# A change to a kernel

A Trainium2 kernel in raw Bass. Each change is traced through the code before it is run; then its result is given, and at the end why.

## The inputs

From the reference program:

~~~python
kernel_name = 'mk_gnn_resnorm_d1_gnn_r32_ecaa13'
_drawn_inputs = setup_inputs
def setup_inputs(seed: int=0):
    np.random.seed(seed)
    _w = jnp.asarray
    def _rec_inputs():
        import jax
        import jax.numpy as jnp
        _gk = jax.random.key(seed)
        x = -7.329e-05 + 0.9999 * jax.random.normal(jax.random.fold_in(_gk, 1), (50000, 512), jnp.float32)
        _s = jax.random.randint(jax.random.fold_in(_gk, 2), (12500,), 0, 50000, jnp.int32)
        _d = jax.random.randint(jax.random.fold_in(_gk, 3), (12500,), 0, 50000, jnp.int32)
        _loop = jnp.arange(50000, dtype=jnp.int32)
        src = jnp.concatenate([_s, _d, _loop])
        dst = jnp.concatenate([_d, _s, _loop])
        _o = jnp.argsort(dst, stable=True)
        src = src[_o]
        dst = dst[_o]
        return (x, src, dst)
    x, src, dst = _rec_inputs()
    def _L0_gnn_setup():
        import jax, jax.numpy as jnp
        import numpy as np
        N = 3125
        E = 25000
        D_IN = 512
        D_OUT = 512
        EPS = 1e-05
        key = jax.random.key(seed)
        k = jax.random.split(key, 7)
        x = jax.random.normal(k[0], (N, D_IN), dtype=jnp.float32)
        edge_index = jax.random.randint(k[1], (2, E), 0, N, dtype=jnp.int64)
        W_l = jax.random.normal(k[2], (D_OUT, D_IN), dtype=jnp.float32) * 0.02
        b_l = jnp.zeros((D_OUT,), dtype=jnp.float32)
        W_r = jax.random.normal(k[3], (D_OUT, D_IN), dtype=jnp.float32) * 0.02
        gamma = jnp.ones((D_OUT,), dtype=jnp.float32)
        beta = jnp.zeros((D_OUT,), dtype=jnp.float32)
        return {'x': x, 'edge_index': edge_index, 'W_l': W_l, 'b_l': b_l, 'W_r': W_r, 'gamma': gamma, 'beta': beta}
    _L0_gnn_all = _L0_gnn_setup()
    _L0_gnn_in = {k: v for k, v in _L0_gnn_all.items() if k in ('W_l', 'b_l', 'W_r', 'gamma', 'beta')}
    del _L0_gnn_all
    return {'x': x, 'src': src, 'dst': dst, 'L0_gnn_W_l': _L0_gnn_in['W_l'], 'L0_gnn_b_l': _L0_gnn_in['b_l'], 'L0_gnn_W_r': _L0_gnn_in['W_r'], 'L0_gnn_gamma': _L0_gnn_in['gamma'], 'L0_gnn_beta': _L0_gnn_in['beta']}
def setup_inputs(seed=0):
    import zlib
    import numpy as np
    out = dict(_drawn_inputs(seed))
    spreads = {'L0_gnn_b_l': (0.0, 0.1), 'L0_gnn_gamma': (1.0, 0.2), 'L0_gnn_beta': (0.0, 0.1)}
    factors = {}
    for name, (base, spread) in spreads.items():
        noise = np.random.default_rng([zlib.crc32(name.encode()), seed]).standard_normal(out[name].shape)
        drawn = base * np.exp(spread * noise) if base else spread * noise
        out[name] = jnp.asarray(drawn.astype(out[name].dtype))
    for name, factor in factors.items():
        out[name] = (out[name] * factor).astype(out[name].dtype)
    return out
~~~

## The kernel

This version passes the check below. Parts that the changes do not touch are left out, as marked.

~~~python
from contextlib import ExitStack
import concourse.bass as bass
from concourse import mybir
ALU = mybir.AluOpType
ACT = mybir.ActivationFunctionType
AX = mybir.AxisListType
F32 = mybir.dt.float32
F32R = mybir.dt.float32r
BF16 = mybir.dt.bfloat16
I32 = mybir.dt.int32
U32 = mybir.dt.uint32
P = 128
TG = 5
GR = TG * P
PW = 2 * P
WIN = 10
# ... lines 17 to 22 left out
BEHIND = 1
# ... lines 24 to 28 left out
NB2 = 9
# ... lines 30 to 33 left out
):
    N, D = x.shape
    E = src.shape[0]
    KC = D // P
    G = N // GR
    LAST = N - G * GR
    U = G
    TILES = -(-N // P)
    LAST_ROWS = N - (TILES - 1) * P
    EB = largest_divisor(E, P)
    NB = E // EB
    BP = largest_divisor(NB, P)
    BC = NB // BP
    HALF = WIN // 2 * U
    assert D == KC * P and KC * P == 512 and 0 < LAST <= P and N + 2 * P < EMPTY and HALF <= 512
    assert G % 2 == 0 and (G - FRONT) % 2 == 0 and WIN * EB >= PW and G > FRONT + 8 and FRONT == MIDDLE + 4 and NB2 < G - 2
# ... lines 50 to 52 left out
    h_dram = nc.dram_tensor("h_scratch", (N + 2 * P, D), F32).ap()
    def rows_in(g):
        return LAST if isinstance(g, int) and g == G else P
    def tiles_in(g):
        return 1 if isinstance(g, int) and g == G else TG
    def group_of(t, g):
        if isinstance(g, int) and g == G:
            return t[G * GR:N, :]
        return t[bass.ds(g * GR, GR), :].rearrange("(p t) f -> p t f", t=TG)
    def part_of(tile, g):
        return tile[0:LAST, 0, :] if isinstance(g, int) and g == G else tile
    def stored(g):
        return 8 * (g - g % 2) + 16
    with ExitStack() as ctx:
        def sem(name):
            return ctx.enter_context(nc.semaphore(name))
# ... lines 69 to 74 left out
        ones_ff = sb("ones_ff", [P, P], F32)
# ... lines 76 to 80 left out
        eps_c = sb("eps_c", [P, 1], F32)
        dump = sb("dump", [P, 2], F32)
# ... lines 83 to 92 left out
        h_out = s1("h_out", [P, 2, TG, D], F32)
# ... lines 94 to 118 left out
        before = s0("before", [BP, BC, U], BF16)
# ... lines 120 to 145 left out
        acc1 = sr("acc1", [P, TG, D], F32)
        acc2 = sr("acc2", [P, TG, D], F32)
        hs = sr("hs", [P, 2, TG, D], F32)
# ... lines 149 to 165 left out
        e_count = sg("e_count", [P, 1], F32)
        general.close()
        xn = sr("xn", [P, 2, D], F32)
        xf = sr("xf", [P, 2, 2, D], F32)
        xe = sr("xe", [P, D], F32)
        xe_hi = sr("xe_hi", [P, D], F32R)
        xe_lo = sr("xe_lo", [P, D], F32R)
        dd = sr("dd", [P, 2, D], F32)
        zz = sr("zz", [P, 2, 2, D], F32)
        spread = sr("spread", [P, PW], F32R)
        hot = sr("hot", [P, HOTS, P], BF16)
        hotx = sr("hotx", [P, WIN, P], BF16)
# ... lines 178 to 188 stand in the diff
        nm2 = s2("nm2", [P, 4, 8], F32)
        sd2 = s2("sd2", [P, 4, 8], F32)
        rs2 = s2("rs2", [P, 4, 8], F32)
        nr2 = s2("nr2", [P, 4, 8], F32)
        pd = [ps("pd0"), ps("pd1")]
        pe_, px, pz, psl, p6, p7 = (ps(n) for n in ("pe", "px", "pz", "psl", "p6", "p7"))
        banks = [(pe_, px), (pz, psl), (p6, p7)]
        spread_to, turned = (pe_, p6), (px, p7)
        z_to = (pz, px)
        turn = [pe_, px, pz, psl, *pd]
        inverse = [p7[:, 8 * r:8 * r + 8] for r in range(4)]
        s_wl_in, s_wr_in, s_src, s_dst, s_vec = (sem(n) for n in (
            "wl_loaded", "wr_loaded", "src_loaded", "dst_loaded", "vec_loaded"))
        s_pad, s_const, s_pool0 = sem("padding_set"), sem("constants_ready"), sem("pool_step")
        s_wc, s_wch, s_wcl, s_wlh, s_wll = (sem(n) for n in ("wc_summed", "wc_hi", "wc_lo", "wl_hi", "wl_lo"))
        s_pv, s_gv = sem("vector_step"), sem("general_vector_step")
        s_tot, s_base, s_before, s_first, s_pick = (sem(n) for n in (
            "blocks_counted", "blocks_summed", "blocks_before", "first_blocks", "picks_ready"))
        s_cast, s_parts, s_win, s_got = (sem(n) for n in ("parts_cast", "parts_ready", "windows_picked", "windows_copied"))
        s_slot0, s_rank, s_member, s_xrank = (sem(n) for n in (
            "slots_marked", "slots_ranked", "extras_marked", "extras_ranked"))
        s_cov, s_covs, s_flag, s_clear = (sem(n) for n in (
            "edges_covered", "cover_summed", "left_over_ready", "sums_cleared"))
        s_xt = [sem(f"xT_loaded{b}") for b in range(2)]
        s_xh, s_xlp, s_xld = sem("x_hi_ready"), sem("x_lo_by_pool"), sem("x_lo_by_vector")
        s_dm, s_ev = sem("h_summed"), sem("h_copied")
        s_st = [sem(f"h_stored{b}") for b in range(2)]
        s_hot, s_slot, s_ct, s_idx, s_wgt = (sem(n) for n in (
            "one_hots_built", "slots_filled", "slots_copied", "indices_ready", "weights_ready"))
        s_is = sem("index_steps")
        s_gn = [sem(f"rows_gathered{h}") for h in range(2)]
        s_gf = [sem(f"neighbours_gathered{h}") for h in range(2)]
        s_ge = sem("extras_gathered")
        s_go = sem("gather_allowed")
        s_t, s_xeh, s_xel, s_spread = (sem(n) for n in (
            "differences_begun", "extras_hi", "extras_lo", "spread_ready"))
        s_e, s_d, s_x, s_dh, s_dl, s_z, s_ze = (sem(n) for n in (
            "extras_spread", "differences_ready", "differences_transposed", "dT_hi_ready", "dT_lo_ready",
            "z_summed", "z_copied"))
        s_sc = [[sem(f"z_added{h}_{b}") for b in range(2)] for h in range(2)]
        s_sl = [sem(f"h_loaded{b}") for b in range(2)]
        s_sl_end = [sem(f"h_end_loaded{i}") for i in range(3)]
        s_a1, s_sq, s_a2 = sem("sums_taken"), sem("squares_ready"), sem("squares_taken")
        s_fz, s_fzd = sem("dump_cleared"), sem("dump_set")
        s_zero, s_zf, s_blk, s_sle, s_eq, s_er, s_sg, s_ss, s_sp, s_sa, s_scg = (sem(n) for n in (
            "zeros_ready", "general_sums_cleared", "block_free", "edges_loaded", "same_row_steps", "repeats_found",
            "sources_gathered", "sums_gathered", "block_summed", "sums_added", "sums_scattered"))
        s_ml, s_mc, s_mm, s_ms, s_mnext = (sem(n) for n in (
# ... lines 237 to 243 stand in the diff
        s_h2e = sem("h2_end_loaded")
        s_x2 = [sem(f"x2_loaded{i}") for i in range(NB2)]
        s_os = [sem(f"out_stored{i}") for i in range(NB2)]
        s_mul, s_add, s_y, s_nm, s_q2, s_sd, s_rs, s_oa, s_od, s_on = (sem(n) for n in (
            "scaled", "shifted", "y_ready", "mean_ready", "squares2_ready", "deviation_ready", "offset_ready",
            "normalised_by_act", "inverse_ready", "normalised_by_dve"))
        block = ctx.enter_context(nc.Block())
        def lo_by_dve(g):
            return KC * g - KC * MIDDLE + KC + 1
        def turns():
            return range(-EARLY, G + LAG + 1)
        later = [(g, t) for g in range(FRONT, G + 1) for t in range(tiles_in(g))]
# ... lines 256 to 259 left out
                return len(later)
            return TG * EARLY + (len(later) - HELD - TG * EARLY) * (u + 1) // (U - REACH)
        def tiles_at(u):
            return later[tiles_by(u - 1):tiles_by(u)]
        def lows(u, places):
            return lambda place: [g + 1 for i, (later_by, at) in enumerate(places) if at == place
                                  for n, (g, t) in enumerate(tiles_at(u - later_by)) if n == i and t == 2 and g < G]
        def pair_at(u):
            return u if 0 <= u < U else None
        def sums_of(g):
            return h_out[:, g % 2] if isinstance(g, int) and G - 2 <= g < G else hs[:, g % 2]
        def read_back(g):
# ... lines 272 to 277 stand in the diff
            return ((0, 2), (2, TG)) if k == G - 1 else ((0, tiles_in(k)),)
        def scales(k):
            return [(t, t + 1) for t in range(tiles_in(k))] if k < 2 or k >= G - 3 else [(0, tiles_in(k))]
        def scaled(k, t):
            return sum(len(scales(j)) for j in range(k)) + 1 + [a <= t < b for a, b in scales(k)].index(True)
        def means(k, t):
            return sum(tiles_in(j) if fine(j) else 1 for j in range(k)) + 1 + (t if fine(k) else 0)
        def by_vector(k):
            return k in (G - 2, G)
# ... lines 287 to 293 stand in the diff
        def _(sp):
            def load_xT(g):
                b = g % 2 if isinstance(g, int) else None
                sp.dma_start(raw[:, b, :, 0:LAST] if g == G else raw[:, b],
                             xT_part if g == G else xT_whole[g]).then_inc(s_xt[b], 16)
            load_xT(0)
            for s, w, m in ((s_wl_in, wT_l, 0), (s_wr_in, wT_r, 1)):
                sp.dma_start(w_raw[:, m], w.rearrange("(c p) f -> p c f", p=P)).then_inc(s, 16)
            sp.dma_start(src_i[:, :, 0:EB], src.rearrange("(c b p) -> b c p", b=BP, p=EB)).then_inc(s_src, 16)
            wide, lot = EB + 2, BP * EB
            def blocks(first, pattern):
                return bass.AP(dst.tensor, first * EB - 1, [*pattern, [1, wide]])
# ... lines 306 to 316 left out
            for h in range(2):
                sp.dma_start(h_dram[N + h * P:N + h * P + P, :], scale_b[:]).then_inc(s_fzd, 16)
            def after_group(g, b):
                if not isinstance(g, int) or g + 2 <= G:
                    sp.wait_ge(s_dm, TG * g + TG)
                    if isinstance(g, int) and g + 2 == G:
# ... lines 323 to 325 left out
                sp.wait_ge(s_ev, TG * g + tiles_in(g))
                sp.dma_start(group_of(h_dram, g), part_of(h_out[:, b], g)).then_inc(s_st[b], 16)
            for g in range(FRONT):
                after_group(g, g % 2)
            def load_sums(g):
                b = g % 2
                sp.wait_ge(s_st[b], stored(g))
                last = min(g + BEHIND, U - 1)
                for h in range(2):
                    for v in (last - 1, last):
                        sp.wait_ge(s_sc[h][v % 2], 16 * (v // 2) + 16)
                if G - 2 <= g < G:
                    sp.wait_ge(s_st[0], stored(G))
                    sp.wait_ge(s_st[1], stored(G - 1))
                elif g >= 2:
                    sp.wait_ge(s_a2, g - 1 if g < G else G - 3)
# ... lines 342 to 354 stand in the diff
                    load2_x(k)
            sp.wait_ge(s_flag, 1)
            with sp.If(sp.value_load(left_over[0:1, 0:1], min_val=0, max_val=1) > 0):
                with sp.Fori(0, (G - FRONT) // 2 - 1) as q:
                    for b in range(2):
                        after_group(2 * q + (FRONT + b), b)
                for g in range(G - 2, G + 1):
                    after_group(g, g % 2)
                sp.wait_ge(s_zero, 1)
                with sp.Fori(0, TILES - 1) as d:
                    sp.dma_start(sum_dram[bass.ds(d * P, P), :], e_sum[:]).then_inc(s_zf, 16)
                sp.dma_start(sum_dram[N - LAST_ROWS:N, :], e_sum[0:LAST_ROWS, :]).then_inc(s_zf, 16)
                sp.wait_ge(s_zf, 16 * TILES)
                sp.sem_inc(s_blk, 1)
# ... lines 369 to 377 left out
                def mean_tile(d, n):
# ... lines 379 to 383 left out
                    sp.sem_inc(s_mnext, 1)
# ... lines 385 to 389 left out
                sp.wait_ge(s_ev, TG * G + 1)
                def correct(g):
                    sp.dma_start(part_of(hs[:, 0], g), group_of(mean_dram, g)).then_inc(s_c[0], 16)
                    sp.dma_start(part_of(hs[:, 1], g), group_of(x, g)).then_inc(s_c[0], 16)
                    sp.dma_start(part_of(h_out[:, 0], g), group_of(h_dram, g)).then_inc(s_c[0], 16)
                    sp.wait_ge(s_c[6], TG * g + tiles_in(g))
                    sp.dma_start(group_of(h_dram, g), part_of(h_out[:, 0], g)).then_inc(s_c[7], 16)
                    sp.wait_ge(s_c[7], 16 * g + 16)
                    sp.sem_inc(s_mnext, 1)
                    sp.wait_ge(s_c[9], g + 1)
                    sp.sem_inc(s_mnext, 1)
                with sp.Fori(0, G) as g:
# ... lines 402 to 407 stand in the diff
                    for g, t in tiles_at(u):
                        if t == tiles_in(g) - 1:
# ... lines 410 to 416 stand in the diff
                        sp.wait_ge(s_ge, 16 * U)
# ... lines 418 to 424 stand in the diff
            load2(KEPT, NB2 - 1)
            sp.wait_ge(s_bnr, 1)
            load2(NB2 - 1, NB2)
            def store2(k):
                i = k % NB2
                for a, b in pieces(k):
                    if by_vector(k):
                        sp.wait_ge(s_on, 1 + (k == G) * TG + b - 1)
                    else:
                        sp.wait_ge(s_oa, by_act(k) - tiles_in(k) + b)
                    sp.dma_start(piece_of(out, k, a, b), piece(hb[i], k, a, b)).then_inc(s_os[i], 16)
            for k in range(G + 1):
                store2(k)
                if k + NB2 <= G:
# ... lines 439 to 445 stand in the diff
        @block.tensor
        def _(pe):
            def product(g, b, t):
                n, i = rows_in(g), (b + t) % 2
                cols = slice(t * P, t * P + n)
                if t == 0:
                    if isinstance(g, int) and g < MIDDLE:
                        pe.wait_ge(s_xlp, KC * g + KC if g > 0 else 1)
                    else:
                        pe.wait_ge(s_xld, lo_by_dve(g))
                if not isinstance(g, int) or TG * g + t >= 2:
                    pe.wait_ge(s_ev, TG * g + t - 1)
                for kc in range(KC):
                    if isinstance(g, int) and g == 0 and t == 0:
# ... lines 460 to 463 left out
                    pe.matmul(pd[i][0:n, :], hi, wc["hi"][:, kc, :], start=kc == 0, stop=False)
                    pe.matmul(pd[i][0:n, :], hi, wc["lo"][:, kc, :], start=False, stop=False)
                    last = pe.matmul(pd[i][0:n, :], lo, wc["hi"][:, kc, :], start=False, stop=kc == KC - 1)
                last.then_inc(s_dm, 1)
            def sum_blocks():
# ... lines 469 to 471 left out
                for s in range(1, BC):
                    last = pe.matmul(psl[0:BP, s:BC], ones_b[0:BP, 0:BP], tot_b[:, 0:BC - s], start=False, stop=s == BC - 1)
                last.then_inc(s_base, 1)
            def find_first():
                pe.wait_ge(s_before, 1)
                for c in range(BC):
                    last = pe.matmul(p6[:, 0:U], ones_b[0:BP, :], before[:, c, :], start=c == 0, stop=c == BC - 1)
                last.then_inc(s_first, 1)
            def pick_windows(a):
# ... lines 481 to 487 left out
                for j in range(2):
                    for c in range(BC):
                        last = pe.matmul(banks[a % 3][j][0:EB, 0:HALF], part_b[:, a, c, :],
                                         pick[:, c, j * WIN // 2:(j + 1) * WIN // 2, :].rearrange("p w u -> p (w u)"),
                                         start=c == 0, stop=c == BC - 1)
                    last.then_inc(s_win, 1)
            def half(t, j):
                return t[0:EB, j * WIN // 2:(j + 1) * WIN // 2, :].rearrange("p w u -> p (w u)")
            def rank_slots():
                pe.wait_ge(s_slot0, 1)
                pe.wait_ge(s_got, 14)
                for j in range(2):
                    last = pe.matmul(banks[0][j][0:EB, 0:HALF], tri[0:EB, 0:EB], half(b2["slot"], j), start=True, stop=True)
                last.then_inc(s_rank, 1)
            def rank_extras():
                pe.wait_ge(s_member, 1)
                for j in range(2):
                    pe.matmul(banks[1][j][0:EB, 0:HALF], tri[0:EB, 0:EB], half(b2["member"], j), start=True, stop=False)
                    last = pe.matmul(banks[1][j][0:EB, 0:HALF], ones_b[0:EB, 0:EB], half(b2["sofar"], j),
                                     start=False, stop=True)
                last.then_inc(s_xrank, 1)
            def sum_cover():
                pe.wait_ge(s_cov, 1)
                pe.matmul(p6[0:1, 0:1], cov[0:EB, 0:1], ones_ff[0:EB, 0:1], start=True, stop=False)
                pe.matmul(p6[0:1, 0:1], qs[0:BP, :], ones_ff[0:BP, 0:1], start=False, stop=True).then_inc(s_covs, 1)
# ... lines 513 to 520 left out
            for g in range(FRONT):
                for t in range(TG):
                    product(g, g % 2, t)
                    for step in between.get((g, t), ()):
                        step()
            def fill_slots(u):
# ... lines 527 to 532 left out
                for w in range(WIN):
                    last = pe.matmul(psl[:, 16:20], hotx[0:EB, w, :], valsx[0:EB, w, u, :], start=w == 0, stop=w == WIN - 1)
                last.then_inc(s_slot, 1)
# ... lines 536 to 544 left out
            def transpose_difference(u, h):
# ... lines 546 to 550 left out
                for kc in range(KC):
                    last = pe.transpose(turned[h][:, kc * P:(kc + 1) * P], dd[:, h, kc * P:(kc + 1) * P], ident[:])
                last.then_inc(s_x, 1)
            def times_wl(out_bank, n, h=0):
                for kc in range(KC):
# ... lines 556 to 558 left out
                    last = pe.matmul(out_bank[0:n, :], lo, wl["hi"][:, kc, :], start=False, stop=kc == KC - 1)
                return last
# ... lines 561 to 567 left out
            def sum_columns(m, acc, tiles):
                for t in tiles:
                    last = pe.matmul(pd[m][:], ones_ff[:], acc[:, t, :], start=t == 1, stop=t == 0)
                return last
            pe.wait_ge(s_flag, 1)
            with pe.If(pe.value_load(left_over[0:1, 0:1], min_val=0, max_val=1) > 0):
# ... lines 574 to 584 left out
                def correct(g, t):
# ... lines 586 to 588 left out
                    if t > 0 or not isinstance(g, int):
                        pe.wait_ge(s_c[4], TG * g + t)
                    for kc in range(KC):
                        last = pe.transpose(px[:, kc * P:kc * P + n], hs[0:n, 0, t, kc * P:(kc + 1) * P], ident[0:n, 0:n])
                    last.then_inc(s_c[2], 1)
                    pe.wait_ge(s_c[4], TG * g + t + 1)
                    if t > 0 or not isinstance(g, int):
                        pe.wait_ge(s_c[6], TG * g + t)
                    times_wl(pz, n).then_inc(s_c[5], 1)
                pe.wait_ge(s_wll, KC)
                with pe.Fori(0, G) as g:
                    for t in range(TG):
                        correct(g, t)
                correct(G, 0)
# ... lines 603 to 610 stand in the diff
                    def plain(i):
                        for g, t in tiles[i:i + 1]:
                            product(g, g % 2, t)
                    if a is not None:
                        spread_extras(a, 0)
                    plain(0)
                    if a is not None:
                        spread_extras(a, 1)
                    plain(1)
                    if a is not None:
                        transpose_difference(a, 0)
                    plain(2)
                    if a is not None:
                        transpose_difference(a, 1)
                    plain(3)
                    if a is not None:
                        correction(a, 0)
                    plain(4)
                    if u + 2 < U:
                        fill_slots(u + 2)
                    if a is not None:
# ... lines 632 to 648 stand in the diff
                n = LAST if isinstance(g, int) and g == G else GR
                if kc == 0:
                    act.wait_ge(s_xt[b], 8 * (g - b) + 16)
                    if not isinstance(g, int) or g >= 2:
                        act.wait_ge(s_dm, TG * g - TG)
                act.activation(x_hi[:, b, kc, 0:n], raw[:, b, kc, 0:n], ACT.Copy).then_inc(s_xh, 1)
            def copy_h(g, b, t):
                n = rows_in(g)
                act.wait_ge(s_dm, TG * g + t + 1)
                if t == 0 and (not isinstance(g, int) or g >= 2):
                    act.wait_ge(s_st[b], 8 * (g - b))
                act.activation(h_out[0:n, b, t, :], pd[(b + t) % 2][0:n, :], ACT.Copy).then_inc(s_ev, 1)
# ... lines 661 to 675 left out
            for g in range(FRONT):
                for t in range(TG):
# ... lines 678 to 683 left out
                    for a in between.get((g, t), ()):
# ... lines 685 to 691 left out
                act.wait_ge(s_x, 2 * u + h + 1)
                if u > 0:
                    act.wait_ge(s_z, 2 * u + h - 1)
                act.activation(dT_hi[h][:].rearrange("p c r -> p (c r)"), turned[h][:], ACT.Copy).then_inc(s_dh, 1)
            def copy_z(u, h):
                act.wait_ge(s_z, 2 * u + h + 1)
                act.wait_ge(s_wgt, u + 1)
                if u > 1:
                    act.wait_ge(s_sc[h][u % 2], 16 * (u // 2))
                act.activation(zz[:, u % 2, h, :], z_to[h][:], ACT.Copy, scale=wgt[:, u % 4, h:h + 1]).then_inc(s_ze, 1)
            def square(g, t):
# ... lines 703 to 709 stand in the diff
                    for b in range(2):
                        for t in range(TG):
                            copy_h(2 * q + (FRONT + b), b, t)
                            if t < KC:
                                x_high(2 * q + (FRONT + b + 1), 1 - b, t)
                for g in range(G - 2, G + 1):
                    for t in range(tiles_in(g)):
                        copy_h(g, g % 2, t)
                        if t < KC and g < G:
                            x_high(g + 1, (g + 1) % 2, t)
                def correct(g):
                    for t in range(tiles_in(g)):
                        n = rows_in(g)
                        act.wait_ge(s_c[2], TG * g + t + 1)
                        if t > 0 or not isinstance(g, int):
# ... lines 725 to 727 left out
                    act.wait_ge(s_c[6], TG * g + tiles_in(g))
                    act.activation(part_of(hs[:, 1], g), part_of(h_out[:, 0], g), ACT.Square).then_inc(s_c[8], 1)
# ... lines 730 to 732 left out
            with act.Else():
                for u in turns():
# ... lines 735 to 744 left out
                    if sp_ is not None:
                        for t in range(3, tiles_in(sp_)):
                            square(sp_, t)
                    plain(tiles[0:2])
                    if a is not None:
                        difference_high(a, 0)
                    plain(tiles[2:3])
                    if a is not None:
                        difference_high(a, 1)
                    plain(tiles[3:4])
                    if pair_at(u + 1) is not None:
                        extras_high(u + 1)
                    if a is not None:
                        copy_z(a, 0)
                    plain(tiles[4:])
# ... lines 760 to 766 stand in the diff
            def means2(k, a, b):
                n, r = rows_in(k), k % 4
                act.wait_ge(s_y, TG * k + b)
                act.activation(nm2[0:n, r, a:b], sum2[0:n, r, a:b], ACT.Copy, scale=-1.0 / D).then_inc(s_nm, 1)
            def squares2(k):
                i, n = k % NB2, rows_in(k)
                if not fine(k):
                    means2(k, 0, tiles_in(k))
                for t in range(tiles_in(k)):
                    if fine(k):
                        means2(k, t, t + 1)
                    act.wait_ge(s_nm, means(k, t))
                    act.activation(hb[i][0:n, t, :], xb[i][0:n, t, :], ACT.Square, bias=nm2[0:n, k % 4, t:t + 1],
                                   accum_out=ssq2[0:n, k % 4, t:t + 1]).then_inc(s_q2, 1)
                act.wait_ge(s_q2, TG * k + tiles_in(k))
                act.activation(sd2[0:n, k % 4, 0:tiles_in(k)], ssq2[0:n, k % 4, 0:tiles_in(k)], ACT.Sqrt,
                               bias=eps_c[0:n], scale=1.0 / D).then_inc(s_sd, 1)
            def normalise(k):
                i, n = k % NB2, rows_in(k)
                act.wait_ge(s_rs, k + 1)
                for t in range(tiles_in(k)):
                    act.activation(hb[i][0:n, t, :], xb[i][0:n, t, :], ACT.Identity, bias=nr2[0:n, k % 4, t:t + 1],
# ... lines 789 to 794 left out
        def _(dve):
# ... lines 796 to 800 left out
            def x_low(g, b, kc):
                n = LAST if isinstance(g, int) and g == G else GR
# ... lines 803 to 810 left out
            dve.sem_inc(s_xld, 1)
            dve.memset(eps_c[:], EPS)
# ... lines 813 to 821 left out
            for kc in range(KC):
                dve.tensor_tensor(w_raw[:, 1, kc, :], w_raw[:, 0, kc, :], w_raw[:, 1, kc, :], ALU.add).then_inc(s_wc, 1)
# ... lines 824 to 840 left out
            dve.scalar_tensor_tensor(e1["code"][:], e1["loop"][:], 2.0, e1["start"][:], ALU.mult, ALU.add)
            link(dve.scalar_tensor_tensor(e1["bad"][:], e1["unsorted"][:], -float(E), e1["start"][:], ALU.mult, ALU.add))
            link(dve.tensor_reduce(tot[:], e1["slot"][:], AX.X, ALU.add))
            dve.tensor_copy(tot_b[:], tot[:]).then_inc(s_tot, 1)
            link(dve.tensor_tensor(e1["bad"][:], e1["bad"][:], e1["pure"][:], ALU.add))
            dve.tensor_reduce(qs[0:BP], e1["bad"][:], AX.XY, ALU.add)
            dve.tensor_scalar(part_b[:, 0], e1["code"][:], 1.0, None, ALU.add)
# ... lines 848 to 853 left out
            link(dve.tensor_tensor(last_f[:], psl[0:BP, 0:BC], tot[:], ALU.add))
            for c in range(BC):
                last = dve.tensor_scalar(before[:, c, :], d256[0:BP, :], last_f[:, c:c + 1], None, ALU.is_ge)
            last.then_inc(s_before, 1)
# ... lines 858 to 864 left out
            for c in range(BC):
                last = dve.tensor_tensor(pick[:, c], first_s[0:BP].unsqueeze(1).to_broadcast([BP, WIN, U]),
                                         block_id[0:BP, c].unsqueeze(2).to_broadcast([BP, WIN, U]), ALU.is_equal)
            last.then_inc(s_pick, 1)
# ... lines 869 to 880 left out
            link(dve.scalar_tensor_tensor(vb, bhi, 256.0, blo, ALU.mult, ALU.add))
            dve.scalar_tensor_tensor(active, code, 0.5, va, ALU.is_ge, ALU.mult)
            link(dve.tensor_tensor(vb, vb, vd, ALU.add))
            link(dve.tensor_tensor(vb, vb, each(d256_1), ALU.subtract))
            dve.wait_ge(s_got, 14)
            link(dve.scalar_tensor_tensor(va, dhi, 256.0, dlo, ALU.mult, ALU.add))
# ... lines 887 to 889 left out
            link(dve.tensor_tensor(va, active, loop, ALU.add))
# ... lines 891 to 901 left out
            for j in range(2):
                lot = slice(j * WIN // 2, (j + 1) * WIN // 2)
                last = dve.tensor_tensor(srel[:, lot].rearrange("p w u -> p (w u)"), banks[0][j][a, 0:HALF],
                                         vb[:, lot].rearrange("p w u -> p (w u)"), ALU.add)
            link(last)
# ... lines 907 to 911 left out
            link(dve.tensor_scalar(valsx[a, :, :, 1], srel, 1.0, None, ALU.add))
# ... lines 913 to 916 left out
            link(dve.tensor_tensor(va, va, vb, ALU.add))
            link(dve.scalar_tensor_tensor(b2["member"][a], code, 1.0, va, ALU.is_equal, ALU.mult))
            for w in range(1, WIN):
                link(dve.tensor_tensor(b2["sofar"][a, w], b2["sofar"][a, w - 1], b2["member"][a, w - 1], ALU.add))
            dve.sem_inc(s_member, 1)
            dve.tensor_reduce(cov[a, 0:1], seen[a], AX.XY, ALU.add)
            x_lows_of(MIDDLE + 2)
            dve.wait_ge(s_xrank, 1)
            for j in range(2):
                lot = slice(j * WIN // 2, (j + 1) * WIN // 2)
                last = dve.scalar_tensor_tensor(vb[:, lot].rearrange("p w u -> p (w u)"), banks[1][j][a, 0:HALF], 1.0,
                                                b2["member"][a, lot].rearrange("p w u -> p (w u)"), ALU.add, ALU.mult)
            link(last)
# ... lines 930 to 934 left out
            link(dve.tensor_scalar(left_f[0:1, :], p6[0:1, 0:1], -1.0, float(E + N), ALU.mult, ALU.add))
# ... lines 936 to 945 left out
            def indices(u):
# ... lines 947 to 954 left out
                dve.scalar_tensor_tensor(idxf[:], view[:, :, 0:2], 256.0, view[:, :, 2:4], ALU.mult, ALU.add)
                dve.tensor_scalar(ndeg[:, k, :], view[:, 0:2, 4], -1.0, None, ALU.mult)
                link(dve.tensor_tensor(cnt[:], view[:, 0:2, 4], view[:, 0:2, 5], ALU.add), s_is)
                dve.tensor_scalar(gi[:, k, :], idxf[:].rearrange("p a b -> p (a b)"), float(EMPTY), None, ALU.add)
                dve.scalar_tensor_tensor(si[:, k, :], idxf[:, 0:2, 0], float(EMPTY), dump[:], ALU.add, ALU.min).then_inc(s_idx, 1)
# ... lines 960 to 962 left out
            def begin(u, h):
# ... lines 964 to 967 left out
                dve.scalar_tensor_tensor(xf[:, b, h, :], xn[:, h, :], ndeg[:, u % 4, h:h + 1], xf[:, b, h, :],
                                         ALU.mult, ALU.add).then_inc(s_t, 1)
# ... lines 970 to 975 left out
            def difference(u, h):
# ... lines 977 to 980 left out
                dve.tensor_tensor(dd[:, h, :], spread_to[h][:], xf[:, u % 2, h, :], ALU.add).then_inc(s_d, 1)
# ... lines 982 to 987 left out
            def take_sums(g):
                n, t = rows_in(g), tiles_in(g)
                dve.wait_ge(read_back(g), stored(g) if g < G - 2 else 16)
                dve.wait_ge(s_clear, 1)
                if g > 0:
                    dve.wait_ge(s_a1, g)
                dve.tensor_tensor(acc1[0:n, 0:t], acc1[0:n, 0:t], sums_of(g)[0:n, 0:t], ALU.add).then_inc(s_a1, 1)
            def take_squares(g):
                n, t = rows_in(g), tiles_in(g)
                dve.wait_ge(s_sq, TG * g + t)
                if g > 0:
                    dve.wait_ge(s_a2, g)
                dve.tensor_tensor(acc2[0:n, 0:t], acc2[0:n, 0:t], sums_of(g)[0:n, 0:t], ALU.add).then_inc(s_a2, 1)
            dve.wait_ge(s_flag, 1)
            with dve.If(dve.value_load(left_over[0:1, 0:1], min_val=0, max_val=1) > 0):
# ... lines 1003 to 1013 left out
                with dve.Fori(0, NB) as n:
# ... lines 1015 to 1025 left out
                    dve.scalar_tensor_tensor(e_write[a], repeated[a], float(EMPTY), e_dst_f[a], ALU.mult, ALU.add)
                    dve.wait_ge(s_sp, n + 1)
                    dve.wait_ge(s_ss, 16 * n + 16)
                    dve.tensor_tensor(e_sum[a, 0:D], pe_[a, :], e_sum[a, 0:D], ALU.add)
                    dve.tensor_tensor(e_sum[a, D:CW], psl[a, 0:CW - D], e_sum[a, D:CW], ALU.add).then_inc(s_sa, 1)
# ... lines 1031 to 1040 left out
                def correct(g):
                    m, tiles = rows_in(g), tiles_in(g)
                    dve.wait_ge(s_c[0], 48 * g + 48)
                    dve.tensor_tensor(hs[0:m, 0, 0:tiles], hs[0:m, 0, 0:tiles], hs[0:m, 1, 0:tiles],
                                      ALU.subtract).then_inc(s_c[1], 1)
                    for t in range(tiles):
# ... lines 1047 to 1050 left out
                        dve.tensor_tensor(h_out[0:m, 0, t, :], pz[0:m, :], h_out[0:m, 0, t, :], ALU.add).then_inc(s_c[6], 1)
                    dve.wait_ge(s_c[6], TG * g + tiles)
                    dve.tensor_tensor(acc1[0:m, 0:tiles], acc1[0:m, 0:tiles], h_out[0:m, 0, 0:tiles], ALU.add)
                    dve.wait_ge(s_c[8], g + 1)
                    dve.tensor_tensor(acc2[0:m, 0:tiles], acc2[0:m, 0:tiles], hs[0:m, 1, 0:tiles], ALU.add).then_inc(s_c[9], 1)
# ... lines 1056 to 1059 left out
                dve.sem_inc(s_done, 1)
            with dve.Else():
                for u in turns():
# ... lines 1063 to 1085 left out
                    x_lows(3)
                    if u == U + 1:
                        take_squares(sums_at(u - 1))
                    if sums_at(u) is not None:
                        take_sums(sums_at(u))
                    if u == U:
                        take_squares(sums_at(u - 1))
                    if pair_at(u + 1) is not None:
                        extras_low(u + 1)
                        begin(u + 1, 0)
                        begin(u + 1, 1)
                    x_lows(4)
# ... lines 1098 to 1103 stand in the diff
            dve.wait_ge(s_bs, 1)
            dve.wait_ge(s_vec, 48)
            dve.wait_ge(s_b2, 1)
            dve.scalar_tensor_tensor(bn[2], pd[1][:], 1.0 / N, bn[1], ALU.mult, ALU.subtract).then_inc(s_b1, 1)
            dve.wait_ge(s_b1, 1)
            dve.tensor_scalar(bn[2], bn[2], 0.0, None, ALU.max).then_inc(s_b1, 1)
            dve.scalar_tensor_tensor(bn[0], pd[0][:], 1.0 / N, vec_b[:, 0], ALU.mult, ALU.add)
            dve.wait_ge(s_b2, 2)
# ... lines 1112 to 1117 stand in the diff
            def shift(k, t):
                i, n, m = k % NB2, rows_in(k), TG * k + t
                dve.wait_ge(s_mul, scaled(k, t))
                if m >= len(turn):
                    dve.wait_ge(s_y, m - len(turn) + 1)
                dve.tensor_tensor(turn[m % len(turn)][0:n, :], hb[i][0:n, t, :], p6[0:n, :], ALU.add).then_inc(s_add, 1)
            def sum_y(k, t):
                i, n, m = k % NB2, rows_in(k), TG * k + t
                dve.wait_ge(s_add, m + 1)
                dve.scalar_tensor_tensor(xb[i][0:n, t, :], turn[m % len(turn)][0:n, :], 0.0, xb[i][0:n, t, :],
                                         ALU.max, ALU.add, accum_out=sum2[0:n, k % 4, t:t + 1]).then_inc(s_y, 1)
            def invert(k):
                n, r, t = rows_in(k), k % 4, tiles_in(k)
# ... lines 1131 to 1135 left out
            def normalise(k):
                i, n = k % NB2, rows_in(k)
                dve.wait_ge(s_rs, k + 1)
                for t in range(tiles_in(k)):
                    dve.tensor_scalar(hb[i][0:n, t, :], xb[i][0:n, t, :], nm2[0:n, k % 4, t:t + 1], rs2[0:n, k % 4, t:t + 1],
                                      ALU.add, ALU.mult).then_inc(s_on, 1)
            for k in range(G + 1):
                tiles = tiles_in(k)
                dve.wait_ge(s_x2[k % NB2], 16 * (k // NB2) + 16)
# ... lines 1145 to 1161 left out
        def _(pool):
# ... lines 1163 to 1166 left out
            pool.memset(ones_ff[:], 1.0)
# ... lines 1168 to 1180 left out
            number(dump[:], [[P, 2]], N, 1).then_inc(s_const, 1)
            def x_low(g, b, kc):
                n = LAST if isinstance(g, int) and g == G else GR
# ... lines 1184 to 1199 left out
            pool.memset(acc1[:], 0.0)
            pool.memset(acc2[:], 0.0).then_inc(s_clear, 1)
# ... lines 1202 to 1206 left out
            with pool.If(left > 0):
# ... lines 1208 to 1211 left out
                with pool.Fori(0, NB) as n:
                    pool.wait_ge(s_sle, 48 * n + 48)
                    pool.sem_inc(s_go, 1)
# ... lines 1215 to 1217 left out
                    pool.sem_inc(s_go, 1)
                    indexed(e_sum[0:EB, :], sum_dram[:, :], N, e_write[0:EB, :], scatter=True).then_inc(s_scg, 16)
                    pool.wait_ge(s_scg, 16 * n + 16)
                    pool.sem_inc(s_blk, 1)
            with pool.Else():
# ... lines 1223 to 1239 left out
                def add_z(u, h):
# ... lines 1241 to 1248 left out
                            pool.wait_ge(s_st[g % 2], stored(g))
                    by = bass.IndirectOffsetOnAxis(ap=si[:, u % 4, h:h + 1], axis=0)
                    pool.indirect_dma_start(out=h_dram[:, :], out_offset=by, in_=zz[:, u % 2, h, :], in_offset=None,
                                            bounds_check=N + 2 * P - 1, oob_is_err=True,
                                            compute_op=ALU.add).then_inc(s_sc[h][u % 2], 16)
                for u in turns():
                    p = pair_at(u)
                    if pair_at(u + 1) is not None:
                        gather(u + 1, 0)
                        gather(u + 1, 1)
                    if pair_at(u - 1) is not None:
# ... lines 1260 to 1270 stand in the diff
                                       scale_b[0:n].unsqueeze(1).to_broadcast([n, b - a, D]), ALU.mult).then_inc(s_mul, 1)
def kernel(**inputs):
    import numpy as np
    import concourse.bacc as bacc
    from concourse.bass_utils import run_bass_kernel_spmd
    x = inputs["x"]
    n, d = x.shape
    whole = n // GR * GR
    arrays = {
        "x": x,
        "xT_whole": x[:whole].reshape(n // GR, P, TG, d // P, P).transpose(0, 4, 3, 2, 1),
# ... lines 1282 to 1298 left out
~~~

## The check

Each version is built for the chip and then run in the instruction-level simulator with its race detector on. The run must end, and the outputs must be finite and agree with the reference within bounds. A version can fail by a data race, a semaphore race, a deadlock, NaN or inf, wrong values, a read of memory that it has not written, or a refusal by the build. The simulator fills memory that was never written with NaN and refuses most reads of bytes that still belong to an earlier tile. The race detector takes semaphore waits and drains, with what follows from them, as order. Queue order serves between TensorE's matmuls and transposes, except in the row-tile case below; on another engine it does not order a compute instruction's write after an earlier compute instruction's read, whatever the distance. It also counts as data races, when nothing orders them, two engines on one PSUM bank and 32-partition quadrant, reads included; two matmuls from different row tiles of one tiling mode into one bank and quadrant; and two Pool instructions in which different Q7 cores both read or both write the same 16 partitions, the cores being counted from each operand's start partition. A wait on an engine's compute instruction covers its earlier compute instructions. Most reads of SBUF or PSUM bytes last written under another tensor's name are refused, padding included.

## Change 1, to the kernel above

~~~diff
--- before.py
+++ after.py
@@ -178,11 +178,10 @@
         right.close()
         one.close()
         s2 = allocator(ctx)
-        EARLY2, KEPT = 2, 6
+        THERE, EARLY2, KEPT = 2, 3, 7
         hx = s2("hx", [P, NB2, 2, TG, D], F32)
-        places = (0, 1, 3, 4, 5, 6, 2, 7, 8)
-        hb = [hx[:, i, 0] for i in places]
-        xb = [hx[:, i, 1] for i in places]
+        hb = [h_out[:, (G - 2) % 2], h_out[:, (G - 1) % 2], hx[:, 1, 0], *(hx[:, i, 0] for i in range(3, NB2))]
+        xb = [hx[:, 0, 0], hx[:, 0, 1], hx[:, 1, 1], *(hx[:, i, 1] for i in range(3, NB2))]
         bn = [hb[NB2 - 1][:, i, :] for i in range(5)]
         sum2 = s2("sum2", [P, 4, 8], F32)
         ssq2 = s2("ssq2", [P, 4, 8], F32)
@@ -237,7 +236,8 @@
             "sums_loaded", "mean_steps", "means_ready", "means_stored", "means_written"))
         s_c = [sem(f"general_{n}") for n in ("loaded", "difference", "transposed", "hi", "lo", "product", "added",
                                              "stored", "squared", "taken")]
-        s_sqs = sem("last_squares_summed")
+        s_q0, s_sqs = sem("first_squares_summed"), sem("last_squares_summed")
+        s_fold, s_b0, s_scale = sem("sums_folded"), sem("first_columns_summed"), sem("scale_ready")
         s_done, s_bs, s_b1, s_b2, s_bnr = (sem(n) for n in (
             "phase_one_done", "columns_summed", "bn_vector", "bn_scalar", "bn_ready"))
         s_h2 = [sem(f"h2_loaded{i}") for i in range(NB2)]
@@ -272,6 +272,13 @@
             return s_sl_end[g - G + 2] if isinstance(g, int) and g >= G - 2 else s_sl[g % 2]
         def sums_at(u):
             return u - LAG if 0 <= u - LAG <= G else None
+        def squares_of(g):
+            return {G - 2: hs[:, (G - 1) % 2], G - 1: acc2}.get(g, sums_of(g)) if isinstance(g, int) else sums_of(g)
+        def group_at(k):
+            return k + (G - THERE if k < THERE else -THERE if k < G else 0)
+        def loads_of(k):
+            i = k % NB2
+            return 16 * (k // NB2) + (0 if i < THERE else 16)
         def fine(k):
             return k < 1 or k >= G - 1
         def pieces(k):
@@ -287,7 +294,7 @@
         def by_act(k):
             return sum(tiles_in(j) for j in range(k + 1) if not by_vector(j))
         def piece_of(t, k, a, b):
-            return group_of(t, k)[:, a:b, :] if k < G else group_of(t, k)
+            return group_of(t, group_at(k))[:, a:b, :] if k < G else group_of(t, k)
         def piece(tile, k, a, b):
             return tile[:, a:b, :] if k < G else part_of(tile, k)
         @block.sync
@@ -342,13 +349,15 @@
                 sp.dma_start(part_of(sums_of(g), g), group_of(h_dram, g)).then_inc(read_back(g), 16)
             def load2_h(k):
                 i = k % NB2
+                if k < THERE:
+                    return
                 if k >= NB2:
                     sp.wait_ge(s_os[i], 16 * (k // NB2))
                 for a, b in pieces(k):
                     sp.dma_start(piece(hb[i], k, a, b), piece_of(h_dram, k, a, b)).then_inc(s_h2[i] if a == 0 else s_h2e, 16)
             def load2_x(k):
                 i = k % NB2
-                sp.dma_start(part_of(xb[i], k), group_of(x, k)).then_inc(s_x2[i], 16)
+                sp.dma_start(part_of(xb[i], k), group_of(x, group_at(k))).then_inc(s_x2[i], 16)
             def load2(first, end):
                 for k in range(first, end):
                     load2_h(k)
@@ -402,6 +411,8 @@
                     correct(g)
                 correct(G)
                 sp.wait_ge(s_done, 1)
+                for k in range(THERE):
+                    sp.dma_start(hb[k], group_of(h_dram, group_at(k))).then_inc(read_back(group_at(k)), 16)
                 load2(0, KEPT)
             with sp.Else():
                 for u in turns():
@@ -410,7 +421,7 @@
                             after_group(g, g % 2)
                     if u == U - REACH:
                         sp.wait_ge(s_dm, TG * G + 1)
-                        load2(0, 1)
+                        load2(0, THERE)
                     if sums_at(u + 1) is not None:
                         load_sums(sums_at(u + 1))
                     if u == U - 1:
@@ -418,7 +429,7 @@
                         for h in range(2):
                             sp.wait_ge(s_gn[h], 16 * U)
                             sp.wait_ge(s_gf[h], 16 * U)
-                        load2(1, EARLY2)
+                        load2(THERE, EARLY2)
                 sp.wait_ge(s_z, 2 * U)
                 load2(EARLY2, KEPT)
             sp.wait_ge(s_done, 1)
@@ -439,7 +450,7 @@
                     load2_x(k + NB2)
                 if k >= 1 and k - 1 + NB2 < G:
                     load2_h(k - 1 + NB2)
-                if k == G - NB2 + 4:
+                if k == G - NB2 + 6:
                     load2_h(G)
             for i in range(NB2):
                 sp.wait_ge(s_os[i], 16 * sum(len(pieces(k)) for k in range(i, G + 1, NB2)))
@@ -603,8 +614,7 @@
                 pe.wait_ge(s_done, 1)
                 for m, acc in enumerate((acc1, acc2)):
                     sum_columns(m, acc, range(1, TG))
-                    last = sum_columns(m, acc, (0,))
-                last.then_inc(s_bs, 1)
+                    sum_columns(m, acc, (0,)).then_inc((s_b0, s_bs)[m], 1)
             with pe.Else():
                 for u in turns():
                     a, tiles = pair_at(u), tiles_at(u)
@@ -632,17 +642,24 @@
                         correction(a, 1)
                 pe.wait_ge(s_a2, G - 2)
                 for t in range(TG):
-                    pe.matmul(pd[1][:], ones_ff[:], acc2[:, t, :], start=t == 0, stop=False)
-                for g in range(G - 2, G + 1):
+                    last = pe.matmul(pd[1][:], ones_ff[:], acc2[:, t, :], start=t == 0, stop=False)
+                last.then_inc(s_q0, 1)
+                def last_squares(g, t):
                     n = rows_in(g)
-                    for t in range(tiles_in(g)):
-                        pe.wait_ge(s_sq, TG * g + t + 1)
-                        last = pe.matmul(pd[1][:], ones_ff[0:n, :], sums_of(g)[0:n, t, :], start=False, stop=g == G)
+                    return pe.matmul(pd[1][:], ones_ff[0:n, :], squares_of(g)[0:n, t, :], start=False, stop=g == G)
+                for t in range(TG):
+                    pe.wait_ge(s_sq, TG * (G - 2) + t + 1)
+                    last_squares(G - 2, t)
+                pe.wait_ge(s_fold, 3)
+                pe.matmul(pd[0][:], ones_ff[:], acc1[:, 0, :], start=True, stop=True).then_inc(s_b0, 1)
+                pe.wait_ge(s_sq, TG * (G - 1) + TG)
+                last_squares(G - 1, TG - 1)
+                pe.wait_ge(s_fold, 5)
+                last_squares(G - 1, 0)
+                pe.wait_ge(s_sq, TG * G + 1)
+                last = last_squares(G, 0)
                 last.then_inc(s_sqs, 1)
-                pe.wait_ge(s_a1, G)
-                sum_columns(0, acc1, range(1, TG))
-                pe.wait_ge(s_a1, G + 1)
-                sum_columns(0, acc1, (0,)).then_inc(s_bs, 1)
+                pe.sem_inc(s_bs, 1)
         @block.scalar
         def _(act):
             def x_high(g, b, kc):
@@ -703,7 +720,9 @@
                 n = rows_in(g)
                 if t == 0:
                     act.wait_ge(s_a1, g + 1)
-                act.activation(sums_of(g)[0:n, t, :], sums_of(g)[0:n, t, :], ACT.Square).then_inc(s_sq, 1)
+                    if g == G - 2:
+                        act.wait_ge(s_q0, 1)
+                act.activation(squares_of(g)[0:n, t, :], sums_of(g)[0:n, t, :], ACT.Square).then_inc(s_sq, 1)
             act.wait_ge(s_flag, 1)
             with act.If(act.value_load(left_over[0:1, 0:1], min_val=0, max_val=1) > 0):
                 with act.Fori(0, (G - FRONT) // 2 - 1) as q:
@@ -760,7 +779,8 @@
                     if s is not None:
                         for t in range(min(3, tiles_in(s))):
                             square(s, t)
-            act.wait_ge(s_bs, 1)
+            act.activation(dump[:, 0:1], eps_c[:], ACT.Sqrt)
+            act.wait_ge(s_b0, 1)
             act.activation(bn[1], pd[0][:], ACT.Square, scale=1.0 / N).then_inc(s_b2, 1)
             act.wait_ge(s_b1, 2)
             act.activation(bn[3], bn[2], ACT.Sqrt, bias=eps_c[:]).then_inc(s_b2, 1)
@@ -1098,6 +1118,16 @@
                     if 0 <= u + 2 < U:
                         indices(u + 2)
                 dve.wait_ge(s_a1, G + 1)
+                dve.tensor_tensor(acc1[:, 0:2], acc1[:, 0:2], acc1[:, 2:4], ALU.add).then_inc(s_fold, 1)
+                dve.wait_ge(s_fold, 1)
+                dve.tensor_tensor(acc1[:, 0], acc1[:, 0], acc1[:, 1], ALU.add).then_inc(s_fold, 1)
+                dve.wait_ge(s_fold, 2)
+                dve.tensor_tensor(acc1[:, 0], acc1[:, 0], acc1[:, 4], ALU.add).then_inc(s_fold, 1)
+                squares = squares_of(G - 1)
+                dve.wait_ge(s_sq, TG * (G - 1) + 4)
+                dve.tensor_tensor(squares[:, 0:2], squares[:, 0:2], squares[:, 2:4], ALU.add).then_inc(s_fold, 1)
+                dve.wait_ge(s_fold, 4)
+                dve.tensor_tensor(squares[:, 0], squares[:, 0], squares[:, 1], ALU.add).then_inc(s_fold, 1)
                 dve.wait_ge(s_a2, G - 2)
                 dve.wait_ge(s_sqs, 1)
                 dve.sem_inc(s_done, 1)
@@ -1112,6 +1142,7 @@
             link(dve.reciprocal(bn[4], bn[3]))
             dve.tensor_tensor(bn[1], vec_b[:, 0], bn[0], ALU.subtract)
             link(dve.tensor_tensor(scale_b[:], bn[4], vec_b[:, 1], ALU.mult))
+            dve.sem_inc(s_scale, 1)
             link(dve.tensor_tensor(bn[1], bn[1], scale_b[:], ALU.mult))
             link(dve.tensor_tensor(p6[:], bn[1], vec_b[:, 2], ALU.add))
             dve.sem_inc(s_bnr, 1)
@@ -1260,11 +1291,14 @@
                         add_z(u - 1, 1)
                     if p is not None:
                         add_z(p, 0)
-            pool.wait_ge(s_bnr, 1)
+            pool.wait_ge(s_scale, 1)
             for k in range(G + 1):
                 i, n = k % NB2, rows_in(k)
                 for j, (a, b) in enumerate(scales(k)):
-                    pool.wait_ge(s_h2[i], 16 * (k // NB2) + 16)
+                    if k < THERE:
+                        pool.wait_ge(read_back(group_at(k)), 16)
+                    else:
+                        pool.wait_ge(s_h2[i], loads_of(k))
                     if any(0 < p[0] < b for p in pieces(k)):
                         pool.wait_ge(s_h2e, 16)
                     pool.tensor_tensor(hb[i][0:n, a:b], hb[i][0:n, a:b],
~~~

### Trace

1. Hunks in order.
- Buffers: THERE=2, EARLY2 2→3, KEPT 6→7. `hb[0:2]` become the halves of `h_out`, `xb[0:2]` the halves of `hx[:,0]`, slot k=2 is `hx[:,1]`, and `hx[:,2]` is unused.
- Semaphores: `s_q0, s_fold, s_b0, s_scale` are new.
- Helpers: `squares_of`, `group_at`, `loads_of`; `piece_of` maps the group.
- SP: `load2_h` skips k<2, `load2_x` maps the group, the general branch loads `hb[0:2]`, load ranges change, and the tail load moves to k=G-3.
- PE: general column sums raise `s_b0` then `s_bs`; the fast tail is reordered on pd[0], pd[1].
- ACT: squares go to `squares_of`; a Sqrt into `dump`; the wait moves from `s_bs` to `s_b0`.
- DVE: folds of acc1 and of acc2, and `s_scale`.
- Pool: starts on `s_scale`, waits `read_back` for k<2, else `loads_of`.

2. Numbers: N=50000, GR=640, G=U=78, LAST=80, NB2=9. `group_at`: 0→76, 1→77, 2→0, 40→38, 77→75, 78→78. That is a permutation, and `rows_in`/`tiles_in` differ only at 78, which maps to itself. x, h and out all use it, so no group is lost or doubled.

3. Where does `h_out` lie against `hx`? `h_out` is 2·5·512·4 = 20480 B, one `hx` slot. It is freed by `one.close()` or an earlier close before `hx`, as far as printed. The earlier `places` put slot 2 at index 6, loaded after `s_done`, while slots 0, 1, 3..6 were loaded while groups 76 and 77 still sat in `h_out`. So `h_out` misses those slots. Slots 7 and 8 are needed by others (step 8), which leaves slot 2. The new lists use slots 0, 1, 3..8 and `h_out` under its own name, so no byte is read under a foreign name.

4. Early loads. At U-REACH, `load2(0, THERE)` writes only `hx[:,0,0]` and `hx[:,0,1]`, the bytes that k=0 took there before. At U-1, k=2 fills `hx[:,1]`; after `s_z`, k=3..6 fill slots 3..6; after `s_done`, k=7 fills slot 7; after `s_bnr`, k=8. Each slot keeps its former release point. h of groups 0..4 is read after SP has passed earlier `load_sums` waits on `s_sc`, as groups 1..5 were.

5. Does `h_out` still hold h when Pool scales it? ACT squares of 76 now go to `hs[:,1]`, of 77 to `acc2`, so `h_out` is not overwritten. `load_sums(76)` waits for adds of v=76 and 77, so the values are final. Pool writes in place after `s_scale`, which follows `s_done`, `s_sqs`, and so all squares and `take_sums`. Its `read_back` wait of 16 is met by one load in either branch.

6. ACT writing `hs[:,1]`: group 75's squares there are read by `take_squares(75)`. PE waits `s_a2` ≥ 76, raises `s_q0`, and ACT waits it at g=76. Could this lock? The printed PE turns need ACT only for pairs up to 77 and later tiles. With `take_squares` at u=U+1 being group 75, LAG is 3, and group 76's squares begin at turn 79. `take_squares(75)` precedes `take_sums(76)` on DVE in that turn, and ACT's last squares of 75 precede `square(76, 0)`. No cycle. `hs[:,1]` gets no later load, since 77 goes to `h_out`; `load_sums(78)` goes to `hs[:,0]`, after `s_a2` ≥ 75. The write of `acc2` for 77 is also after `s_q0`, so PE has read the old `acc2`.

7. Folds: acc1 tiles 0+2, 1+3, then 0+1, then +4, each with a wait between; PE reads tile 0 at `s_fold` 3. For 77, `s_sq` ≥ 389 covers tiles 0..3 while ACT writes tile 4, disjoint; `s_fold` 5 leaves tiles 0..3 in tile 0. PE adds tile 4 at 390, tile 0 at fold 5, and group 78 at 391. Nothing is counted twice. All `s_fold` increments come from DVE in order. pd[1] has one start; pd[0]'s start is in another bank, so it clears none of pd[1]'s bits, which the Trainium skill ties to bank and quadrant.

8. Does ACT write `bn[1]` too early? It now follows `s_b0`, not the end of all sums. `bn[1]` is `hx[:,8,0,1,:]`. `acc1`, `acc2`, `hs` total 40960 B, live to `s_sqs`, and so missed slots 0, 1, 3..6 before; they lie in slots 7, 8 and above. At `s_b0` PE has finished acc1 tile 0 and all of `hs[:,1]` (76 comes before the pd[0] product). Still live are `acc2` and `hs[:,0]` tile 0. The tensors `xn`, `xf`, `zz` and the rest, over 34 KB, come later on `sr` and cannot fit above `hx`, so `sr` must grow downward: acc1 on top, then acc2, hs. If acc1 ended exactly at the end of `hx`, `bn[1]` would be `acc2[:,1]` and would race with fold 5. If the three lie at least 4096 B higher, it falls in the tail of `hs[:,1]`, which is finished. The sizes that fix the shift are left out, so neither is proved; moving 76 into `hs[:,1]` fits the safe layout.

9. PSUM: ACT reads pd[0] while PE writes pd[1], another bank. DVE reads pd[1] after `s_sqs`, and pd[0] after `s_b2`. `pe.sem_inc(s_bs)` is a sequencer step, which the Trainium skill warns is no completion signal, but DVE has already waited `s_sqs`, raised by the last matmul itself.

10. `dump` and `eps_c`: ACT has waited `s_a1` ≥ 79, later on DVE than the last `indices` read of `dump` and the `eps_c` memset. Nothing printed reads `dump` afterwards. In the general branch the `s_c` chain with DVE gives the order.

11. Pool counts: k=9, i=0: one load, 16. k=77, i=5: loads 5, 14, ..., 77 give nine, 144, plus `s_h2e`. k=78, i=6: nine, 144. `scale_b` is linked before `sem_inc(s_scale)`; DVE only reads it afterwards, and Pool touches no p6.

12. Tail: `load2_h(78)` at k=75 waits `s_os[6]` ≥ 128, stores 6..69, all issued. SP needs ACT's normalise of 75 first. A lock would need group 78's shift ahead of `invert(75)`; those loop lines are left out, and four-deep statistics make a lead of three unlikely. x of 78 went out at k=69.

13. General branch: `hb[0:2]` are loaded after `s_done` and the `s_c[7]` waits, so the stored h is complete. It repeats the `bn[1]` question against acc2 only there.

14. Ranking: no certain fault appears. The riskiest access is ACT's early `bn[1]`, which `squares_of` 76 in `hs[:,1]` before `s_b0` most likely covers; next is the late tail load. A pass is forecast, with a data race as the remaining possibility.

Verdict before the run: it passes the check (chance of passing: 71 in 100).

### Result

The version passed the check. It also gave the right result on a Trainium2 chip.

## Why change 1 passed

A near version read memory that it had not written, or went out of bounds:

~~~text
RuntimeError: Attempt to read data for sbuf tensor hx (id: 113) accessed memory that's potentially conflicting with
  - h_out (line 70, 
~~~

From that version to this one:

~~~diff
--- before.py
+++ after.py
@@ -181,5 +181,5 @@
         THERE, EARLY2, KEPT = 2, 3, 7
         hx = s2("hx", [P, NB2, 2, TG, D], F32)
-        hb = [hx[:, 2, (G - 2) % 2], hx[:, 2, (G - 1) % 2], hx[:, 1, 0], *(hx[:, i, 0] for i in range(3, NB2))]
+        hb = [h_out[:, (G - 2) % 2], h_out[:, (G - 1) % 2], hx[:, 1, 0], *(hx[:, i, 0] for i in range(3, NB2))]
         xb = [hx[:, 0, 0], hx[:, 0, 1], hx[:, 1, 1], *(hx[:, i, 1] for i in range(3, NB2))]
         bn = [hb[NB2 - 1][:, i, :] for i in range(5)]
~~~

The easiest break is the name under which the last two groups' sums are read. In the kernel, `sums_of(g)` returns `h_out[:, g % 2]` for groups 76 and 77, so SP reads their h back into `h_out`. The change keeps those sums on chip and lets Pool scale them where they lie. That is legal only if Pool's operand carries the name that wrote the bytes. The line that does so is `hb = [h_out[:, (G - 2) % 2], h_out[:, (G - 1) % 2], hx[:, 1, 0], ...]`.

The near version differs in just those two entries: `hx[:, 2, (G - 2) % 2], hx[:, 2, (G - 1) % 2]`. Its message refuses a read of `hx` because the bytes potentially conflict with `h_out`, so `hx` overlaps `h_out`. The overlap is likely at slot 2; the message gives no offsets and names no reader, which is likely Pool's multiply for k=0. The rule comes from the message and from the stated check: most reads of bytes last written under another tensor's name are refused.

In the final version no entry of `hb` or `xb` uses `hx[:, 2]`, and `hb[0]` and `hb[1]` are the tiles that the read-back filled. Before the change `hb` was wholly in `hx`, with each slot refilled under that name.

The trace in hindsight. One condition in step 8 is incomplete: in its own layout `bn[1]` lies in `hs[:,1]` only for a shift of 4096 to 12288 B, and a larger shift would put it in `hs[:,0]`. Step 3 decided it: "no byte is read under a foreign name" is the condition that the near version broke. Its placing of `h_out` at slot 2 was an inference from load times, and the message supports the overlap without giving the offset.

Recounted and right: 20480 B for `h_out` and for an `hx` slot, 40960 B in step 8, 144 in step 11, 128 in step 12.

Step 8 rested on left-out allocator lines and a guessed layout, and step 12 on left-out loop lines ("unlikely"). The pass settles both for the path that ran: no race on `bn[1]`, no lock at the tail. Step 13's general branch is not shown to have run, so its doubt stays open.

To carry over. When a change consumes data where an earlier phase left it, check that the consumer's operand is the tensor under whose name those bytes were last written. Most reads through a new tensor laid over the same bytes, before that tensor has been written there, are refused by this simulator whatever the address.
